# A change to a kernel

A Trainium2 kernel in Tile. Each change is traced through the code before it is run; then its result is given, and at the end why.

## The inputs

From the reference program:

~~~python
kernel_name = 'mk_conv_seq_d4_conv_nhwc64_59bde8'
~~~

The reference program's inputs, by name, type and shape:

~~~text
x: float32 [4, 64, 64, 64]
L0_conv_Wq: float32 [64, 64]
L0_conv_bq: float32 [64]
L0_conv_Wk: float32 [64, 64]
L0_conv_bk: float32 [64]
L0_conv_Wv: float32 [64, 64]
L0_conv_bv: float32 [64]
L0_conv_gamma: float32 [1]
L1_conv_w_theta: float32 [64, 8]
L1_conv_w_phi: float32 [64, 8]
L1_conv_w_g: float32 [64, 32]
L1_conv_w_o: float32 [32, 64]
L1_conv_b_o: float32 [64]
L1_conv_u_theta: float32 [8]
L1_conv_u_phi: float32 [8]
L1_conv_u_g: float32 [32]
L1_conv_u_o: float32 [64]
L1_conv_sigma: float32 []
L2_conv_gn_w: float32 [64]
L2_conv_gn_b: float32 [64]
L2_conv_Wq: float32 [64, 64]
L2_conv_bq: float32 [64]
L2_conv_Wk: float32 [64, 64]
L2_conv_bk: float32 [64]
L2_conv_Wv: float32 [64, 64]
L2_conv_bv: float32 [64]
L2_conv_Wp: float32 [64, 64]
L2_conv_bp: float32 [64]
L3_conv_gamma: float32 [64]
L3_conv_beta: float32 [64]
L3_conv_wq: float32 [64, 64]
L3_conv_bq: float32 [64]
L3_conv_wk: float32 [64, 64]
L3_conv_bk: float32 [64]
L3_conv_wv: float32 [64, 64]
L3_conv_bv: float32 [64]
L3_conv_wp: float32 [64, 64]
L3_conv_bp: float32 [64]
~~~

## The kernel

This version passes the check below. Parts that the changes do not touch are left out, as marked.

~~~python
from contextlib import ExitStack
import concourse.bass as bass
import concourse.tile as tile
from concourse import mybir
from concourse.bass import ds
from concourse.masks import make_identity
FP = mybir.dt.float32
I32 = mybir.dt.int32
AF = mybir.ActivationFunctionType
ALU = mybir.AluOpType
AX = mybir.AxisListType
PSUM = bass.MemoryType.PSUM
SUM_MIN, SUM_MAX = 1e-25, 1e30
def general_path(tc: tile.TileContext, a: dict, out: bass.AP):
    ctx = ExitStack()
    with ctx:
        nc = tc.nc
        x = a["x"]
        B, H, W, C = x.shape
        N = H * W
        P = 128
        NB = N // P
        CH = 1024
        NCH = N // CH
        const = ctx.enter_context(tc.tile_pool(name="const", bufs=1))
        small = ctx.enter_context(tc.tile_pool(name="small", bufs=4))
        xin_p = ctx.enter_context(tc.tile_pool(name="xin", bufs=2))
        xa_p = ctx.enter_context(tc.tile_pool(name="xa", bufs=2))
        qk_p = ctx.enter_context(tc.tile_pool(name="qk", bufs=1))
        v_p = ctx.enter_context(tc.tile_pool(name="v", bufs=2))
        p_p = ctx.enter_context(tc.tile_pool(name="p", bufs=9))
        pt_p = ctx.enter_context(tc.tile_pool(name="pt", bufs=3))
        o_p = ctx.enter_context(tc.tile_pool(name="o", bufs=2))
        ps_s = ctx.enter_context(tc.tile_pool(name="ps_s", bufs=2, space=PSUM))
        ps_t = ctx.enter_context(tc.tile_pool(name="ps_t", bufs=2, space=PSUM))
        ps_o = ctx.enter_context(tc.tile_pool(name="ps_o", bufs=2, space=PSUM))
        def s_tile():
            return ps_s.tile([P, CH], FP, tag="s", name="s")
        def t_tile():
            return ps_t.tile([P, 512], FP, tag="t", name="t")
        def o_tile():
            return ps_o.tile([P, 512], FP, tag="o", name="o")
        def load_x(b):
            t = xin_p.tile([P, NB, C], FP, tag="xin", name="xin")
            half = NB // 2
            src = x[b].rearrange("h w c -> (h w) c").rearrange("(t p) c -> p t c", p=P)
            nc.sync.dma_start(t[:, :half, :], src[:, :half, :])
            nc.sync.dma_start(t[:, half:, :], src[:, half:, :])
            return t
        xin = load_x(0)
        def ctile(shape, name):
            return const.tile(shape, FP, tag=name, name=name)
        def column(dst, src):
            nc.scalar.dma_start(dst, src.rearrange("(c o) -> c o", o=1))
        def rows(dst, src):
            nc.scalar.dma_start(dst, src.partition_broadcast(dst.shape[0]))
# ... lines 57 to 70 left out
        def twice(name, src):
            t = ctile([C, 2, C], name)
            for i in range(2):
                nc.scalar.dma_start(t[:, i, :], src)
            return t.rearrange("p i f -> p (i f)")
        def column_twice(name, src):
            t = ctile([P, 1], name)
            for i in range(2):
                column(t[i * C : (i + 1) * C, :], src)
            return t
# ... lines 81 to 132 left out
            def col(name):
                return ctile([r, 1], f"{name}_{n}")
            def inverse_norm(dst, squares):
                nc.scalar.activation(dst, squares, AF.Sqrt)
                nc.vector.tensor_scalar(dst, dst, 1e-12, None, ALU.add)
                nc.vector.reciprocal(dst, dst)
# ... lines 139 to 171 left out
        def scores(dst, q, blk, k, c, kk, step):
            for i in range(2):
                r = slice(i * step, i * step + kk)
                nc.tensor.matmul(
                    dst[:, ds(i * 512, 512)],
                    q[r, ds(blk * P, P)],
                    k[r, ds(c * CH + i * 512, 512)],
                    start=True, stop=True,
                )
        def project(dst, w, rhs, m, evacuate):
            for c in range(NCH):
                s = s_tile()
                for i in range(2):
                    nc.tensor.matmul(
                        s[:m, ds(i * 512, 512)], w, rhs[:, ds(c * CH + i * 512, 512)],
                        start=True, stop=True,
                    )
                evacuate(c, dst, s)
        def biased(bias):
            def evacuate(c, dst, s):
                if c % 2 == 0:
                    nc.vector.tensor_scalar(dst[:, ds(c * CH, CH)], s, bias, None, ALU.add)
                else:
                    nc.scalar.activation(dst[:, ds(c * CH, CH)], s, AF.Identity, bias=bias)
            return evacuate
        def values(v, w, bias, rhs):
            for g in range(NB // 8):
                t = t_tile().rearrange("p (i f) -> p i f", f=C)
                for i in range(8):
                    nc.tensor.matmul(t[:, i, :], rhs[:, ds((g * 8 + i) * P, P)], w, start=True, stop=True)
                nc.vector.tensor_tensor(
                    v[:, g * 8 : g * 8 + 8, 0:C], t, bias.unsqueeze(1).to_broadcast([P, 8, C]), ALU.add
                )
        def attention(q, k, v, kk, step, nch, d, group, finish):
# ... lines 206 to 209 left out
            def stage_s(u):
                blk, c = divmod(u, nch)
                if c == 0:
                    nms[blk] = small.tile([P, nch], FP, tag=f"nm{nch}", name="nm")
                s = s_tile()
                scores(s, q, blk, k, c, kk, step)
                return s
            def stage_exp(u, s):
                blk, c = divmod(u, nch)
                nm = nms[blk]
                nc.vector.tensor_reduce(nm[:, c : c + 1], s, AX.X, ALU.max, negate=True)
                p = p_p.tile([P, CH], FP, tag="p", name="p")
                nc.scalar.activation(p, s, AF.Exp, bias=nm[:, c : c + 1])
                return p
            def stage_t(u, p):
                pt = pt_p.tile([P, 8, P], FP, tag="pt", name="pt")
                for h in range(2):
                    t = t_tile().rearrange("p (i f) -> p i f", f=P)
                    for i in range(4):
                        nc.tensor.transpose(t[:, i, :], p[:, ds((4 * h + i) * P, P)], ident)
                    if h == 0:
                        nc.vector.tensor_copy(pt[:, 0:4, :], t)
                    else:
                        nc.scalar.copy(pt[:, 4:8, :], t)
                return pt
# ... lines 235 to 248 left out
            def combine(blk, o):
# ... lines 250 to 252 left out
                if i == 0:
                    on[g] = o_p.tile([P, group, d], FP, tag=f"on{d}", name="on")
                if nch == 1:
                    total = o[:, 0, :]
                else:
                    least = small.tile([P, 1], FP, tag="least", name="least")
                    nc.vector.tensor_reduce(least, nm, AX.X, ALU.min)
                    wgt = small.tile([P, nch], FP, tag="wgt", name="wgt")
                    nc.scalar.activation(wgt, nm, AF.Exp, bias=least, scale=-1.0)
                    ow = small.tile([P, nch, d], FP, tag="ow", name="ow")
# ... lines 263 to 265 left out
                    total = small.tile([P, d], FP, tag="total", name="total")
                    nc.vector.tensor_reduce(total, ow.rearrange("p c f -> p f c"), AX.X, ALU.add)
                rz = small.tile([P, 1], FP, tag="rz", name="rz")
# ... lines 269 to 282 left out
        def transposed(o, d, name):
            t = t_tile()
            for i in range(4):
                nc.tensor.transpose(t[:d, ds(i * P, P)], o[:, i, :], ident)
            oT = o_p.tile([d, 512], FP, tag=name, name=name)
            nc.scalar.copy(oT, t[:d, :])
            return oT
        def big(name):
            return qk_p.tile([P, N], FP, tag=name, name=name)
        def xa(name):
            return xa_p.tile([C, N], FP, tag="xa", name=name)
        def layer0(xin):
# ... lines 295 to 303 left out
            v = v_p.tile([P, NB, C + 1], FP, tag="v", name="v0")
            values(v, wv0, bv0, xT)
            acc = [o_tile(), o_tile(), t_tile(), t_tile()]
            LAG = 6
            ps, vs, nms, zs = {}, {}, {}, {}
            for u in range(NB * NCH + LAG):
                if u < NB * NCH:
                    i, c = divmod(u, NCH)
                    if c == 0:
                        nms[i] = small.tile([P, NCH], FP, tag="nm0", name="nm0")
                        zs[i] = small.tile([P, NCH], FP, tag="z0", name="z0")
# ... lines 315 to 318 left out
                    p = ps[u] = p_p.tile([P, CH], FP, tag="p", name="p")
                    nc.scalar.activation(p, s, AF.Exp, bias=nm[:, c : c + 1], accum_out=z[:, c : c + 1])
                    if c == NCH - 1:
                        least = small.tile([P, 1], FP, tag="least", name="least")
                        nc.vector.tensor_reduce(least, nm, AX.X, ALU.min)
                        wgt = small.tile([P, NCH], FP, tag="wgt", name="wgt")
                        nc.scalar.activation(wgt, nm, AF.Exp, bias=least, scale=-1.0)
                        nc.vector.tensor_tensor(z, z, wgt, ALU.mult)
                        rz = small.tile([P, 1], FP, tag="rz", name="rz")
# ... lines 328 to 330 left out
                        vs[i] = o_p.tile([P, NCH, C], FP, tag="vs", name="vs")
# ... lines 332 to 354 left out
        def layer1(x1):
            q, k = big("q"), big("k")
            def plain(c, dst, s):
                (nc.vector.tensor_copy if c % 2 else nc.scalar.copy)(dst[:64, ds(c * CH, CH)], s[:64, :])
            def pooled(c, dst, s):
                nc.vector.tensor_reduce(
                    dst[:96, ds(c * (CH // 4), CH // 4)].rearrange("p (a b) -> p a b", b=W // 2),
                    s[:96, :].rearrange("p (a i b j) -> p a b i j", i=2, b=W // 2, j=2),
                    AX.XY, ALU.max,
                )
            project(q, wth1, x1, 64, plain)
            project(k, wpg1, x1, 96, pooled)
            M = N // 4
            g = v_p.tile([P, M // P, D2 + 1], FP, tag="g", name="g1")
            nc.gpsimd.memset(g[:, :, D2 : D2 + 1], 1.0)
            t = t_tile().rearrange("p (i f) -> p i f", f=D2)
            for i in range(M // P):
                nc.tensor.transpose(t[:, i, :], k[64:96, ds(i * P, P)], ident[64:96, 64:96])
            nc.vector.tensor_copy(g[:, :, 0:D2], t[:, 0 : M // P, :])
            x2 = xa("x2")
            def finish(i, o):
                oT = transposed(o, D2 + 1, "oT1")
                cols = ds(i * 512, 512)
                t = t_tile()
                nc.tensor.matmul(t[:C, :], wo1, oT, start=True, stop=True)
                nc.vector.scalar_tensor_tensor(
                    x2[:, cols], t[:C, :], sigma1, x1[:, cols], ALU.mult, ALU.add
                )
            attention(q, k, g, D8, 32, 1, D2 + 1, 4, finish)
            return x2
        def inverse_deviation(dst, var, eps):
            nc.vector.tensor_scalar(dst, var, eps, None, ALU.add)
            nc.scalar.activation(dst, dst, AF.Sqrt)
            nc.vector.reciprocal(dst, dst)
        def layer2(x2):
            G = C // 2
            xc, sq = big("q"), big("k")
            grouped = lambda ap: ap.rearrange("p (g r) -> p g r", g=G)
            stat = small.tile([C, G], FP, tag="stat2", name="stat2")
            mean = small.tile([C, G], FP, tag="mean2", name="mean2")
# ... lines 395 to 403 left out
            stat = small.tile([C, G], FP, tag="stat2", name="stat2")
# ... lines 405 to 407 left out
            rstd = small.tile([C, G], FP, tag="rstd2", name="rstd2")
            inverse_deviation(rstd, t[:C, :G], 1e-5)
            fac = small.tile([C, C], FP, tag="fac2", name="fac2")
# ... lines 411 to 422 left out
            v = v_p.tile([P, NB, H + 1], FP, tag="v", name="v2")
# ... lines 424 to 450 left out
            def finish(g, o):
                for r in range(2):
                    t = t_tile()
                    rr = slice(r * C, (r + 1) * C)
                    nc.tensor.matmul(t[:C, :], wp2[rr, :], o[rr, :, 0:H], start=True, stop=True)
                    nc.vector.scalar_tensor_tensor(
                        x3v[:, r, 8 * g : 8 * g + 8, :], t[:C, :].rearrange("p (t c) -> p t c", c=H), bp2,
                        x2v[:, r, 8 * g : 8 * g + 8, :], ALU.add, ALU.add,
                    )
            attention(q, k, v, H, H, NCH, H + 1, 8, finish)
            return x3
        def layer3(x3, dst):
            h, sq = xa("h3"), big("k")
            stat = small.tile([C, 1], FP, tag="stat3", name="stat3")
# ... lines 465 to 467 left out
            mean = small.tile([C, 1], FP, tag="mean3", name="mean3")
            nc.vector.tensor_copy(mean, t[:C, 0:1])
            nc.vector.tensor_scalar(h, x3, mean, None, ALU.subtract)
            stat = small.tile([C, 1], FP, tag="stat3", name="stat3")
# ... lines 472 to 474 left out
            fac = small.tile([C, 1], FP, tag="fac3", name="fac3")
# ... lines 476 to 481 left out
            v = v_p.tile([P, NB, C + 1], FP, tag="v", name="v3")
            nc.gpsimd.memset(v[:, :, C : C + 1], 1.0)
            values(v, wv3, bv3, h)
            def finish(g, o):
                oT = transposed(o, C + 1, "oT3")
                t = t_tile().rearrange("p (i f) -> p i f", f=C)
                for i in range(4):
                    nc.tensor.matmul(t[:, i, :], oT[:, ds(i * P, P)], wp3, start=True, stop=False)
                    nc.tensor.matmul(
                        t[:, i, :], h[:, ds((g * 4 + i) * P, P)], ident[:C, :C], start=False, stop=True
                    )
                y = o_p.tile([P, 4, C], FP, tag="y", name="y")
                nc.vector.tensor_copy(y, t[:, 0:4, :])
                nc.sync.dma_start(dst[:, g * 4 : g * 4 + 4, :], y)
# ... lines 496 to 504 left out
def fast_path(tc: tile.TileContext, a: dict, out: bass.AP, bad):
    nc = tc.nc
    x = a["x"]
    B, H, W, C = x.shape
    N = H * W
    P = 128
    W2 = W // 2
    S = N // 2
    NC = S // 512
    NB = N // P
    D8, D2 = C // 8, C // 2
    MID, ALONE, LATE, END = range(4)
    ctx = ExitStack()
    ctx.enter_context(tc.manual_schedule())
    pool = lambda name, bufs, **kw: ctx.enter_context(tc.tile_pool(name=name, bufs=bufs, **kw))
# ... lines 520 to 522 left out
    s_tile = lambda: ps_s.tile([P, 1024], FP, tag="s", name="s")
    acc_tile = lambda: ps_a.tile([P, 512], FP, tag="a", name="acc")
    x_tile = lambda name: x_p.tile([P, S], FP, tag="x", name=name)
    p_tile = lambda: p_p.tile([P, 1024], FP, tag="p", name="p")
    o_tile = lambda name: o_p.tile([P, 512], FP, tag=name, name=name)
    half = lambda i: slice(i * C, (i + 1) * C)
    quarter = lambda q: slice(q * 32, q * 32 + 32)
    chunk = lambda c: ds(c * 512, 512)
    wide = lambda j: ds(j * 1024, 1024)
    every = slice(0, P)
    def tokens(ap):
        return ap.rearrange("(k r) (i w) c -> r w k i c", r=4, i=2)
    def load_x(st, parts=((slice(None), lambda r, i: nc.sync.dma_start),)):
        if "xin" not in st:
            st["xin"] = x_tile("xin").rearrange("p (k i c) -> p k i c", i=2, c=C)
        t = st["xin"]
        src = tokens(x[st["b"]])
        for ks, queue in parts:
            for r in range(4):
                for i in range(2):
                    queue(r, i)(t[r * W2 : (r + 1) * W2, ks, i, :], src[r, :, ks, i, :])
    def ctile(shape, name):
        return const.tile(shape, FP, tag=name, name=name)
    load = [nc.scalar.dma_start, nc.sync.dma_start]
    def column(name, src, reps=2):
        t = ctile([P, 1], name)
        n = P // reps
        for i in range(reps):
            load[0](t[i * n : (i + 1) * n, :], src.rearrange("(c o) -> c o", o=1))
        return t
    def rows(dst, src):
        load[0](dst, src.partition_broadcast(dst.shape[0]))
    def diagonal(name, src):
        t = ctile([P, P], name)
        nc.gpsimd.memset(t, 0.0)
        for i in range(2):
            load[0](t[half(i), half(i)], src)
        return t
    def fourfold(name, src):
        t = ctile([P, P], name)
        for i in range(2):
            for j in range(2):
                load[0](t[half(i), half(j)], src)
        return t
    state = [{"b": b} for b in range(B)]
    scratch = x_tile("scratch")
    form = {}
    def load_bias(n, bq):
        load[0](form[n][1], bq.rearrange("(c o) -> c o", o=1))
    def load_form(n, at, wq, wk):
        w, b = scratch[:, at : at + P].rearrange("p (j f) -> p j f", j=2), scratch[0:C, at + P : at + P + 1]
        load[0](w[0:C, 0, :], wq)
        load[-1](w[0:C, 1, :], wk)
        form[n] = w, b, scratch[0:C, at + P + 1 : at + 3 * P + 1].rearrange("p (j f) -> p j f", j=2)
    idle = scratch[:, 12 * P : 16 * P]
    nc.vector.memset(idle, 0.0)
    def keep_busy(n):
        for _ in range(n):
            nc.tensor.matmul(s_tile()[:, 0:256], idle[:, 0:P], idle[:, 0:256], start=True, stop=True)
    load_form(0, 0, a["L0_conv_Wq"], a["L0_conv_Wk"])
    load[:] = [nc.sync.dma_start]
    load_x(state[0], [(slice(0, 8), lambda r, i: (nc.sync if r < 2 else nc.scalar).dma_start)])
    load_bias(0, a["L0_conv_bq"])
    load_x(state[0], [(slice(8, 16), lambda r, i: nc.sync.dma_start)])
    ident = ctile([P, P], "ident")
    make_identity(nc, ident)
# ... lines 589 to 592 left out
    def twice(dst, src):
        for i in range(2):
            load[0](dst[half(i), :], src)
    def form_transposes(n, t):
        w, b, wT = form[n]
        for j in range(2):
            nc.tensor.transpose(t[0:C, ds(j * C, C)], w[0:C, j, :], ident[0:C, 0:C])
        for i in range(2):
            nc.vector.tensor_copy(wT[:, :, half(i)], t[0:C, 0 : 2 * C].rearrange("p (j f) -> p j f", j=2))
    def form_product(n, t):
        nc.tensor.matmul(t, form[n][2][:, 0, :], form[n][2][:, 1, :], start=True, stop=True)
    def form_bias(n, t):
        nc.tensor.matmul(t, form[n][2][:, 1, :], form[n][1], start=True, stop=True)
    def form_scaled(n, i, t, factor):
        nc.vector.tensor_scalar(blocks[n][i], t, factor, None, ALU.mult)
# ... lines 608 to 612 left out
    NCHECK = B * (NB + 2 + 2 * NC * 8)
    all_z, all_r = ctile([P, NCHECK], "all_z"), ctile([P, NCHECK], "all_r")
    checks = [0]
    def check_columns(n):
        i = checks[0]
        checks[0] += n
        return all_z[:, i : i + n], all_r[:, i : i + n]
    minus_half = ctile([P, W2], "minus_half")
    nc.gpsimd.memset(minus_half, -0.5)
    def inverse_root(dst, src, steps=0):
        n = src.shape[-1]
        nc.gpsimd.tensor_tensor(dst, src, minus_half[:, 0:n], ALU.pow)
        yield from [MID] * steps
        t = small.tile([P, W2], FP, tag="newton", name="newton")[:, 0:n]
        nc.vector.tensor_tensor(t, dst, dst, ALU.mult)
        nc.vector.tensor_tensor(t, t, src, ALU.mult)
        nc.vector.tensor_scalar(t, t, -0.5, 1.5, ALU.mult, ALU.add)
        nc.vector.tensor_tensor(dst, dst, t, ALU.mult)
    now = [0]
    due, before, urgent = {}, {}, []
    later = []
    back = {"gen": iter(()), "at": None, "credit": 0.0, "tempo": 1.0, "alone": -1}
    def background(tempo, *phases):
        def pieces():
            for ph in phases:
                yield from ph
        assert back["at"] is None
        back.update(gen=pieces(), credit=0.0, tempo=tempo)
        back["at"] = next(back["gen"], None)
    def drain():
        while back["at"] is not None:
            while urgent:
                urgent.pop(0)[1]()
            back["at"] = next(back["gen"], None)
    def ready(place):
        at = back["at"]
        if place == LATE and back["alone"] == now[0]:
            return False
        return back["credit"] >= 1.0 and (at == place or place == MID and at == ALONE)
    def advance(place):
        if place == MID and urgent and urgent[0][0] <= now[0]:
            back["alone"] = now[0]
            urgent.pop(0)[1]()
        elif ready(place):
            if back["at"] == ALONE:
                back["alone"] = now[0]
            back["credit"] -= 1.0
            back["at"] = next(back["gen"], None)
    def step(first=None):
        back["credit"] = min(back["credit"] + back["tempo"], 3.0)
        for f in before.pop(now[0], ()):
            f()
        if first is not None:
            first()
        work = due.pop(now[0], [])
        for n, f in enumerate(work[:2]):
            if n == 1:
# ... lines 670 to 681 left out
        advance(END)
        now[0] += 1
    def until(st, *names):
        while not all(n in st for n in names):
            yield MID
    def parts(within, whole):
        if within is None or whole:
            yield slice(0, 512)
            if within is not None:
                within()
        else:
            yield slice(0, 256)
            within()
            yield slice(256, 512)
    def banks(on):
        if on == "both" and now[0] < 2:
            bank = [acc_tile(), acc_tile()]
            return bank, bank
        s = s_tile()
        bank = [s[:, chunk(i)] for i in range(2)]
        return bank if on == "both" else s, bank
    def evacuate(on, dst, src, bias=None):
        if on == "DVE":
            if bias is None:
                nc.vector.tensor_copy(dst, src)
            else:
                nc.vector.tensor_scalar(dst, src, bias, None, ALU.add)
        elif on == "both":
            m = dst.shape[-1] // 2
            evacuate("DVE", dst[:, 0:m], src[0], bias)
            evacuate("ACT", dst[:, m:], src[1], bias)
        elif bias is None:
            nc.scalar.copy(dst, src)
        else:
            nc.scalar.activation(dst, src, AF.Identity, bias=bias)
    def project(on, dst, w, rhs, bias=None, exchanged=False):
        for j in range(NC // 2):
            yield MID
            s, bank = banks(on)
            for i in range(2):
                for e in range(2):
                    nc.tensor.matmul(
                        bank[i][half(e), :], w[half(i), half(e)],
                        rhs[half(i), chunk(2 * j + (1 - e if exchanged else e))], start=True, stop=True,
                    )
            evacuate(on, dst[:, wide(j)], s, bias)
    def swapped(name, t):
        o = x_tile(name)
        for i in range(2):
            nc.sync.dma_start(o[half(i), :], t[half(1 - i), :])
        return o
    def values(v, w, rhs, bias):
        for g in range(2):
            yield MID
            s = s_tile()
            for k in range(8):
                nc.tensor.matmul(s[:, ds(k * P, P)], rhs[:, ds((g * 8 + k) * P, P)], w, start=True, stop=True)
            nc.vector.tensor_tensor(
                v[:, g * 16 : g * 16 + 16, :], s.rearrange("p (k f) -> p k f", f=C),
                bias.unsqueeze(1).to_broadcast([P, 16, C]), ALU.add,
            )
    def transposed(on, st):
        xin = st.pop("xin")
        xT = st["x"] = x_tile("xT")
        for g in range(2):
            yield MID
            s, bank = banks(on)
            for i in range(8):
                nc.tensor.transpose(bank[i // 4][:, ds(i % 4 * P, P)], xin[:, g * 8 + i, :, :].rearrange("p i c -> p (i c)"), ident)
            evacuate(on, xT[:, wide(g)], s)
    def before0(on, st):
        yield from transposed(on, st)
        q = x_tile("q")
        yield from project(on, q, blocks[0][0], st["x"], blocks[0][1])
        st["q"] = q, swapped("q_swapped", q)
        st["v"] = x_tile("v").rearrange("p (j f) -> p j f", f=C)
        yield from values(st["v"], wv0, st["x"], bv0)
    def first_queries(st):
        st["q"] = x_tile("q"), x_tile("q_swapped")
        st["v"] = x_tile("v").rearrange("p (j f) -> p j f", f=C)
        A, col = blocks[0]
        st["todo"] = [project("both", q, A, st["x"], col, exchanged=n == 1) for n, q in enumerate(st["q"])]
        for g in st["todo"]:
            next(g)
        yield from first_half(st)
    def first_half(st):
        for g in st["todo"]:
            yield MID
            next(g)
    def second_half(st, v):
        yield from values(v, wv0, st["x"], bv0)
        for g in st.pop("todo"):
            yield MID
            for _ in g:
                pass
    def layer0(st):
        q, k, v = st.pop("q"), st["x"], st.pop("v")
        pairs = NB * NC // 2
        acc, ps, zs, scaled = {}, {}, {}, {}
        zsum, rz = check_columns(NB)
        def queries(m, i, e):
            c, n = divmod(m // 2, 4)
            return q[(c + i) % 2][half(i), ds(c // 2 * 1024 + m % 2 * 512 + n * P + e * C, C)]
        def first(u):
            m, c = divmod(u, NC)
            if c == 0:
                zs[m] = small.tile([P, NC], FP, tag="z0", name="z0")
            s = s_tile()
            for i in range(2):
                for e in range(2):
                    nc.tensor.matmul(
                        s[half(e), chunk(i)], queries(m, i, e), k[half(i), chunk(c)], start=True, stop=True
                    )
            p = ps[u] = p_tile()
# ... lines 796 to 799 left out
        def scale(t):
            vs = scaled[t] = z_p.tile([P, C], FP, tag="vs", name="vs", bufs=1)
            for e in range(2):
                if 0 <= t - e < pairs:
                    m = 2 * (t - e) // NC
                    nc.scalar.activation(
                        vs[half(e), :], v[half(e), m, :], AF.Copy, scale=rz[half(e), m : m + 1]
                    )
        def add(t, e, n, vs, cols):
            if 0 <= t < pairs:
                m, c = divmod(2 * t + n, NC)
                if m == 0 and e == 0 and c not in acc:
                    acc[c] = acc_tile()
                for i in range(2):
                    nc.tensor.matmul(
                        acc[c][half(i), cols], vs[half(e), :], ps[2 * t + n][half(e), chunk(i)][:, cols],
                        start=(m == 0 and e == 0), stop=(m == NB - 1 and e == 1),
                    )
                    yield
        def adds(t, n, within=None):
            for cols in parts(within, t * 2 < NC or t >= pairs - NC // 2):
                lower, upper = add(t, 0, n, scaled[t], cols), add(t - 1, 1, n, scaled[t], cols)
                for row_tile in (lower, upper) * 3:
                    next(row_tile, None)
            if n == 1:
                del scaled[t]
                for u in (2 * t - 2, 2 * t - 1):
                    ps.pop(u, None)
        def finish(cs):
            xT = st["x"]
            for c in cs:
                nc.vector.scalar_tensor_tensor(xT[:, chunk(c)], acc.pop(c), gamma0, xT[:, chunk(c)], ALU.mult, ALU.add)
            if not acc:
                st["done0"] = True
        start = now[0]
        for t in range(pairs + 1):
            g = start + t + 3
            before.setdefault(g, []).append(lambda t=t: scale(t))
            due.setdefault(g, []).extend([lambda *within, t=t, n=n: adds(t, n, *within) for n in range(2)])
        for g, cs in ((2, (0, 1)), (3, (2, 3))):
            due[start + pairs + g].append(lambda cs=cs: finish(cs))
        for t in range(pairs):
            step(lambda: (first(2 * t), first(2 * t + 1)))
        return start + pairs + 4
    def layer1(on, st, bank):
        yield from until(st, "done0")
        x1 = st["x"]
        th = x_tile("th")
        yield from project(on, th, wth1, x1)
        M = N // 4
        NK = M // P
        rest = x_tile("pg")
        pgs = rest[:, 0 : M // 2], rest[:, M // 2 : M]
        g = rest[:, M : M + NK * 32].rearrange("p (k f) -> p k f", f=32)
        for j in range(NC // 2):
            yield MID
            s = s_tile()
            for i in range(2):
                for d in range(2):
                    nc.tensor.matmul(
                        s[half(d), chunk(i)], wpg1[half(i), :], x1[half(i), chunk(2 * j + d)], start=True, stop=True
                    )
            nc.vector.tensor_reduce(
# ... lines 863 to 865 left out
        for d in range(2):
            nc.sync.dma_start(pgs[1][half(d), :], pgs[0][half(1 - d), :])
        yield MID
        s = s_tile()
# ... lines 870 to 876 left out
        def scores(j, k):
            ss = [s_tile() for e in range(2)]
            n, d = divmod(k, 2)
            for m in range(2):
                for e in range(2):
                    for i in range(2):
                        r = slice((2 * e + i) * 32, (2 * e + i) * 32 + D8)
                        nc.tensor.matmul(
                            ss[e][half(m), chunk(i)], pgs[0 if e == d else 1][r, ds(n * P + m * C, C)],
                            th[r, chunk(2 * j + i)], start=True, stop=True,
                        )
# ... lines 888 to 892 left out
            if k == 1:
                zaccs[j] = x_tile("zacc1").rearrange("p (e f) -> p e f", e=2)
            zs = [ps[j, 0][e] if k == 1 else zaccs[j][:, e, :] for e in range(2)]
            def accumulate():
                for e in range(2):
                    nc.vector.tensor_tensor(zaccs[j][:, e, :], zs[e], pk[e], ALU.add)
# ... lines 899 to 935 left out
        def last(j):
            s = s_tile()
            for e in range(2):
                for i in range(2):
                    nc.tensor.matmul(s[half(i), chunk(e)], wo1[half(e), half(i)], os[j][half(e), :], start=True, stop=True)
            del os[j]
            nc.vector.scalar_tensor_tensor(x1[:, wide(j)], s, bo1, x1[:, wide(j)], ALU.add, ALU.add)
        def finish(j):
            if not bank:
                yield ALONE
            yield from normalise(j)
            yield MID
            yield ALONE
            last(j)
# ... lines 950 to 968 left out
        while end is not None:
            yield at
            at = next(end, None)
            end = end if at is not None else None
        yield from finish(1)
        st["done1"] = True
    def add_quarters(z, sums):
        for r in range(4):
            nc.tensor.matmul(z[quarter(r), :], lanes, sums[:, r, :, :], start=True, stop=True)
    def attention(st, turned_by, arranged, last, not_before, name, final=None):
# ... lines 979 to 981 left out
        def first(u):
            c, j = divmod(u, NB)
            s = s_tile()
            for i in range(2):
                for e in range(2):
                    nc.tensor.matmul(
                        s[half(e), chunk(i)], k[(j + i) % 2][half(i), ds(j // 2 * P + e * C, C)], q[half(i), chunk(c)],
                        start=True, stop=True,
                    )
            p = ps[u] = p_tile()
            nc.scalar.activation(p, s, AF.Exp)
            if j == 1:
                zaccs[c] = z_p.tile([P, 1024], FP, tag="zacc", name="zacc")
# ... lines 995 to 1000 left out
        def turn_blocks(c):
            t = p_tile()
            nc.vector.transpose(t, zaccs.pop(c))
            def sum_blocks():
                zsums[c] = small.tile([P, 32], FP, tag="zsums", name="zsums")
                nc.vector.tensor_reduce(zsums[c], t.rearrange("p (n k) -> p n k", k=32), AX.X, ALU.add)
            later.append(sum_blocks)
# ... lines 1008 to 1030 left out
        def by_query(sums):
            return sums.rearrange("p (i n r) -> p r n i", i=2, n=4)
        def turn(c):
# ... lines 1034 to 1044 left out
            t = os[c] = o_p.tile([P, 2 * 4, C], FP, tag="turned", name="turned")
# ... lines 1046 to 1056 left out
    def before2(on, st):
        x2 = st["x"]
        G = H // 2
        xc, xn = x_tile("xc"), x_tile("xn")
        grouped = lambda ap: ap.rearrange("p (g r) -> p g r", r=S // G)
        small_tile = lambda name: small.tile([P, G], FP, tag=name, name=name)
# ... lines 1063 to 1093 left out
        fac = small.tile([P, G, 2], FP, tag="fac2", name="fac2")
# ... lines 1095 to 1143 left out
    def layer2(st, not_before):
        xv = st["x"].rearrange("p (h g e n) -> p e g n h", h=H, e=2, n=4)
        def last(c, t):
            t = t.rearrange("p (i n) h -> p i n h", i=2)
            s = s_tile()
            for e in range(2):
                for i in range(2):
                    nc.tensor.matmul(
                        s[half(i), ds(e * 512, 256)], wp2[half(e), :], t[half(e), i, :, :], start=True, stop=True
                    )
            for e in range(2):
                x_out = xv[:, e, c, :, :]
                nc.vector.scalar_tensor_tensor(
                    x_out, s[:, ds(e * 512, 256)].rearrange("p (n h) -> p n h", h=H), bp2, x_out, ALU.add, ALU.add
                )
        return attention(st, ident, "p (n i) f -> p n i f", last, not_before, "done2")
    def before3(on, st):
        yield from until(st, "done2")
        h = st["x"]
        col = lambda name: small.tile([P, 1], FP, tag=name, name=name)
        stat = small.tile([P, 2], FP, tag="stat3", name="stat3")
# ... lines 1165 to 1175 left out
        stat = small.tile([P, 2], FP, tag="stat3", name="stat3")
# ... lines 1177 to 1198 left out
        st["k"] = h, swapped("h_swapped", h)
        st["q"] = x_tile("q")
        yield from project(on, st["q"], blocks[3][0], h, blocks[3][1])
        hT, hb = x_tile("hT"), x_tile("hb")
        for g in range(2):
            yield MID
# ... lines 1205 to 1215 left out
    def layer3(st, not_before):
        hb = st.pop("x").rearrange("p (k i f) -> p k i f", i=2, f=C)
        dst = tokens(out[st["b"]])
        def last(c, t):
            ks, i = slice(c // 2 * 8, c // 2 * 8 + 8), c % 2
            nc.vector.tensor_tensor(t, t, hb[:, ks, i, :], ALU.add)
            for r in range(4):
                queue = nc.scalar if c == NC - 1 and st["b"] == B - 1 and r % 2 else nc.sync
                queue.dma_start(dst[r, :, ks, i, :], t[r * W2 : (r + 1) * W2, :, :])
        def final(acc, sums):
            z = acc_tile()[:, 0:8]
# ... lines 1227 to 1232 left out
            t = o_p.tile([P, 2 * 4, C], FP, tag="turned", name="turned")
            ks = slice((NC - 1) // 2 * 8, (NC - 1) // 2 * 8 + 8)
            turned = []
            for m in range(2):
# ... lines 1237 to 1240 left out
                for n in range(2):
                    nc.tensor.matmul(s[:, ds(n * P, P)], o[:, ds(n * P, P)], wv3, start=True, stop=True)
                turned.append(s)
            set_bad = count_bad()
            for m, s in enumerate(turned):
# ... lines 1246 to 1256 left out
            for r in range(4):
                queue = nc.scalar if r % 2 else nc.sync
                queue.dma_start(dst[r, :, ks, (NC - 1) % 2, :], t[r * W2 : (r + 1) * W2, :, :])
        return attention(
            st, wv3, "p (i n) f -> p n i f", last, not_before, "done3", final if st["b"] == B - 1 else None
        )
    def alone(*phases):
        background(1.0, *phases)
        drain()
    s0, s1, s2, s3 = state
    def rest(phase):
        yield MID
        yield from phase
    keep_busy(2)
    form_transposes(0, s_tile())
# ... lines 1272 to 1274 left out
    form_scaled(0, 0, t, 1.0)
    st0 = transposed("both", s0)
    next(st0)
    next(st0)
    t = s_tile()[:, 0:1]
    form_bias(0, t)
    form_scaled(0, 1, t, 1.0)
    keep_busy(1)
    alone(first_queries(s0))
    avg2 = ctile([P, P], "avg2")
    nc.gpsimd.memset(avg2, 1.0 / (2 * N))
    scratch2 = x_tile("scratch2")
    avg16 = scratch2[:, 0:P].rearrange("p (g j) -> p g j", j=D8)
    nc.gpsimd.memset(avg16, 1.0 / (D8 * N))
# ... lines 1289 to 1298 left out
    rows(sigma1, a["L1_conv_sigma"])
    bo1 = column("bo1", a["L1_conv_b_o"])
    gw2, gb2 = ctile([P, C], "gw2"), column("gb2", a["L2_conv_gn_b"])
    rows(gw2, a["L2_conv_gn_w"])
    bqk2, bv2 = ctile([P, 2, C], "bqk2"), ctile([P, H], "bv2")
    rows(bqk2[:, 0, :], a["L2_conv_bq"])
    rows(bqk2[:, 1, :], a["L2_conv_bk"])
    rows(bv2, a["L2_conv_gn_b"])
    bv2c, bp2 = column("bv2c", a["L2_conv_bv"]), column("bp2", a["L2_conv_bp"])
    load_form(3, 4 * P, a["L3_conv_wq"], a["L3_conv_wk"])
    load_bias(3, a["L3_conv_bq"])
# ... lines 1310 to 1315 left out
    rows(bv3, a["L3_conv_bp"])
    g3, b3 = column("g3", a["L3_conv_gamma"]), column("b3", a["L3_conv_beta"])
    wl2 = scratch2[0:C, P : P + 8 * C].rearrange("p (i j f) -> p i j f", i=4, j=2)
    for i, n in enumerate(("Wq", "Wk", "Wv", "Wp")):
# ... lines 1320 to 1327 left out
    spectra = (
        ("theta", [(wth1[:, q * 32 : q * 32 + D8], every, slice(0, D8)) for q in range(4)]),
        ("phi", [(wpg1[:, q * 32 : q * 32 + D8], every, slice(0, D8)) for q in range(2)]),
        ("g", [(wpg1[:, 8:32], every, slice(0, 24)), (wpg1[:, 40:48], every, slice(24, 32))]),
        ("o", [(wo1[quarter(q), half(q % 2)], quarter(q), slice(0, C)) for q in range(4)]),
    )
    at = 10 * C
# ... lines 1335 to 1345 left out
    def constants():
# ... lines 1347 to 1364 left out
        for d in range(2):
            nc.tensor.matmul(t[half(d), 512:513], w2[0:C, 2, :], ones[0:C, 0:1], start=True, stop=True)
        form_product(3, t[:, 128:256])
        form_bias(3, t[:, 513:514])
# ... lines 1369 to 1372 left out
        row_sum = small.tile([P, 1], FP, tag="row_sum", name="row_sum")
# ... lines 1374 to 1377 left out
        for i in range(2):
            nc.vector.tensor_copy(wv3[half(i), half(i)], t[half(i), 256:320])
        nc.vector.tensor_tensor(bv3, bv3, t[:, 320:384], ALU.add)
        def inverse_norm(dst, squares):
            t = columns("squares")
            nc.vector.tensor_scalar(t, squares, 1e-37, None, ALU.max)
            yield from inverse_root(dst, t, 1)
            nc.vector.tensor_tensor(dst, dst, t, ALU.mult)
            nc.vector.tensor_scalar(dst, dst, 1e-12, None, ALU.add)
            nc.vector.reciprocal(dst, dst)
        columns = lambda name: small.tile([P, 4], FP, tag=name, name=name)
        t, sq, rn, rs = columns("t"), columns("sq"), columns("rn"), columns("rs")
        col = lambda tile, i: tile[:, i : i + 1]
        shapes = [a["L1_conv_w_" + n].shape for n, _ in spectra]
        for i, (n, dsts) in enumerate(spectra):
            w, u, s, vb = loaded[n]
            nc.vector.tensor_tensor(u, w, u, ALU.mult)
            nc.vector.tensor_reduce(col(t, i), u, AX.X, ALU.add)
            yield MID
        nc.vector.tensor_tensor(sq, t, t, ALU.mult)
        yield MID
        yield MID
        pt = s_tile()
        for i, (r, d) in enumerate(shapes):
            nc.tensor.matmul(pt[:, i : i + 1], ones[:r, :], sq[:r, i : i + 1], start=True, stop=True)
        yield from inverse_norm(rn, pt[:, 0:4])
        nc.vector.tensor_tensor(t, t, rn, ALU.mult)
        for i, (n, dsts) in enumerate(spectra):
            nc.vector.tensor_scalar(loaded[n][3], ones, col(t, i), None, ALU.mult)
        yield MID
        yield MID
        pt = s_tile()
        for i, (n, dsts) in enumerate(spectra):
            (r, d), (w, u, s, vb) = shapes[i], loaded[n]
            nc.tensor.matmul(pt[:, ds(i * P, d)], vb[:r, :], w[:r, :], start=True, stop=True)
        for i, (n, dsts) in enumerate(spectra):
            d, (w, u, s, vb) = shapes[i][1], loaded[n]
            nc.vector.tensor_copy(s, pt[:, ds(i * P, d)])
            nc.vector.tensor_tensor(u, s, s, ALU.mult)
            nc.vector.tensor_reduce(col(sq, i), u, AX.X, ALU.add)
        yield from inverse_norm(rn, sq)
        for i, (n, dsts) in enumerate(spectra):
            w, u, s, vb = loaded[n]
            nc.vector.tensor_scalar(u, s, col(rn, i), None, ALU.mult)
            nc.vector.tensor_tensor(u, s, u, ALU.mult)
            nc.vector.tensor_reduce(col(rs, i), u, AX.X, ALU.add)
            yield MID
        nc.vector.reciprocal(rs, rs)
        for i, (n, dsts) in enumerate(spectra):
            if n == "o":
                nc.vector.tensor_tensor(col(rs, i), col(rs, i), sigma1, ALU.mult)
            for dst, part, cols in dsts:
                nc.vector.tensor_scalar(dst, loaded[n][0][part, cols], rs[part, i : i + 1], None, ALU.mult)
    def pause(n):
        yield from [MID] * n
    def loads(st):
        yield MID
        load_x(st)
    background(1.0, rest(st0), second_half(s0, s0["v"]), pause(6), constants(), loads(s1), pause(6), before0("DVE", s1), loads(s2))
    layer0(s0)
    drain()
    background(3.0, layer1("DVE", s0, False), before2("DVE", s0))
    free = layer0(s1)
    drain()
    background(3.0, layer1("ACT", s1, True), before0("ACT", s2))
    free = layer2(s0, free)
    drain()
    background(1.0, before2("DVE", s1), loads(s3))
    free = layer0(s2)
    drain()
    background(3.0, layer1("ACT", s2, True), before0("ACT", s3))
    free = layer2(s1, free)
    drain()
    background(1.0, before2("DVE", s2))
    free = layer0(s3)
    drain()
    background(3.0, layer1("ACT", s3, True), before3("ACT", s0))
    free = layer2(s2, free)
    drain()
    background(0.6, before3("ACT", s1))
    free = layer3(s0, free)
    drain()
    background(0.6, before2("ACT", s3))
    free = layer3(s1, free)
    drain()
    background(0.6, before3("ACT", s2))
    free = layer2(s3, free)
    drain()
    background(0.6, before3("ACT", s3))
    free = layer3(s2, free)
    drain()
    count = 2 * 4
    in_range, in_range_r, least = ctile([P, count + 2], "in_range"), ctile([P, count], "in_range_r"), ctile([P, 1], "least")
    def most_in_range():
        assert checks[0] == NCHECK - count
        for i, (seen, bound) in enumerate(((all_z, SUM_MAX), (all_r, 1.0 / SUM_MIN))):
            seen = seen[:, 0 : NCHECK - count]
            nc.vector.tensor_scalar(seen, seen, bound, None, ALU.is_le)
            nc.vector.tensor_reduce(in_range[:, count + i : count + i + 1], seen, AX.X, ALU.min)
    def rest_in_range(z, r):
        assert checks[0] == NCHECK
        nc.gpsimd.tensor_scalar(in_range[:, 0:count], z, SUM_MAX, None, ALU.is_le)
        nc.gpsimd.tensor_scalar(in_range_r, r, 1.0 / SUM_MIN, None, ALU.is_le)
        nc.gpsimd.tensor_tensor(in_range[:, 0:count], in_range[:, 0:count], in_range_r, ALU.mult)
    def count_bad():
        nc.vector.tensor_reduce(least, in_range, AX.X, ALU.min)
        t = acc_tile()
        nc.tensor.matmul(t[0:1, 0:1], least, ones[:, 0:1], start=True, stop=True)
        return lambda: nc.vector.tensor_scalar(bad, t[0:1, 0:1], -1.0, float(P), ALU.mult, ALU.add)
    before.setdefault(now[0] + NC * NB // 2 - 6, []).append(most_in_range)
    layer3(s3, free)
    while due or urgent:
        step()
    assert not later
    ctx.close()
def conv_seq_kernel(tc: tile.TileContext, a: dict, out: bass.AP):
    nc = tc.nc
    with tc.tile_pool(name="flag", bufs=1) as flag:
        bad = flag.tile([1, 1], I32, name="bad")
        fast_path(tc, a, out, bad)
        n_bad = nc.values_load(bad[0:1, 0:1], min_val=0, max_val=128, skip_runtime_bounds_check_because="it is a count of 128 partitions")
        with tc.If(n_bad > 0):
            general_path(tc, a, out)
_INS = [
# ... lines 1502 to 1509 left out
def kernel(**inputs):
    import numpy as _np
    import concourse.bacc as _bacc
    import concourse.tile as _tile
    from concourse import mybir as _mybir
    from concourse.bass_utils import run_bass_kernel_spmd as _run
    nc = _bacc.Bacc("TRN2", target_bir_lowering=False, num_devices=1)
    arrays, args = {}, {}
    for name in _INS:
# ... lines 1519 to 1522 left out
        args[name] = nc.dram_tensor(
# ... lines 1524 to 1526 left out
    out = nc.dram_tensor("out_0_dram", shape, FP, kind="ExternalOutput").ap()
# ... lines 1528 to 1532 left out
~~~

## The check

Each version is built for the chip and then run in the instruction-level simulator with its race detector on. The run must end, and the outputs must be finite and agree with the reference within bounds. A version can fail by a data race, a semaphore race, a deadlock, NaN or inf, wrong values, a read of memory that it has not written, or a refusal by the build. The simulator fills memory that was never written with NaN and refuses most reads of bytes that still belong to an earlier tile. Tile gives a tile its slot at its first write; tiles of one tag take their slots in the order in which the code first writes them, while other ready work may be reordered; a deadlock over slots is found when the kernel is built.

## Change 1, to the kernel above

~~~diff
--- before.py
+++ after.py
@@ -749,8 +749,19 @@
             for i in range(8):
                 nc.tensor.transpose(bank[i // 4][:, ds(i % 4 * P, P)], xin[:, g * 8 + i, :, :].rearrange("p i c -> p (i c)"), ident)
             evacuate(on, xT[:, wide(g)], s)
+    def load_transposed(st, first, rate):
+        xT = st["x"] = []
+        src = x[st["b"]].rearrange("h (i w) c -> i w c h", i=2)
+        def column(n):
+            if n == 0:
+                xT.append(x_tile("xT"))
+            i, w = divmod(n, W2)
+            dst = xT[0][half(i), :].rearrange("c (h w) -> w c h", w=W2)
+            nc.sync.dma_start(dst[w], src[i, w])
+        for n in range(W):
+            before.setdefault(now[0] + first + n // rate, []).append(lambda n=n: column(n))
     def before0(on, st):
-        yield from transposed(on, st)
+        (st["x"],) = st["x"]
         q = x_tile("q")
         yield from project(on, q, blocks[0][0], st["x"], blocks[0][1])
         st["q"] = q, swapped("q_swapped", q)
@@ -1430,19 +1441,19 @@
                 nc.vector.tensor_scalar(dst, loaded[n][0][part, cols], rs[part, i : i + 1], None, ALU.mult)
     def pause(n):
         yield from [MID] * n
-    def loads(st):
-        yield MID
-        load_x(st)
-    background(1.0, rest(st0), second_half(s0, s0["v"]), pause(6), constants(), loads(s1), pause(6), before0("DVE", s1), loads(s2))
+    background(1.0, rest(st0), second_half(s0, s0["v"]), pause(6), constants(), pause(14), before0("DVE", s1))
+    load_transposed(s1, 6, 2)
     layer0(s0)
     drain()
     background(3.0, layer1("DVE", s0, False), before2("DVE", s0))
+    load_transposed(s2, 0, 1)
     free = layer0(s1)
     drain()
     background(3.0, layer1("ACT", s1, True), before0("ACT", s2))
     free = layer2(s0, free)
     drain()
-    background(1.0, before2("DVE", s1), loads(s3))
+    background(1.0, before2("DVE", s1))
+    load_transposed(s3, 0, 1)
     free = layer0(s2)
     drain()
     background(3.0, layer1("ACT", s2, True), before0("ACT", s3))
~~~

### Trace

1. Hunks, in order.
 - Hunk 1 adds `load_transposed(st, first, rate)`. It queues 64 closures in `before`, each issuing one `nc.sync.dma_start` from DRAM `x[b]` into an `x_tile("xT")` (tag "x", [128, 2048] fp32).
 - Hunk 1 also replaces `yield from transposed(on, st)` in `before0` by `(st["x"],) = st["x"]`. That removes one `xin` tile, 16 PE transposes, two "s" PSUM tiles and two evacuations per image for s1 to s3.
 - Hunk 2 deletes `loads`, changes the first background list (`pause(14)`), and calls `load_transposed(s1, 6, 2)`, `(s2, 0, 1)` and `(s3, 0, 1)`.

2. Does the new layout equal the old one?
 - Old: `tokens` maps h = 4k + r and splits W into (i w). `xin` partitions are r*32 + w. Transposing block k puts partition i*64 + c at column k*128 + r*32 + w = h*32 + w.
 - New: `xT[0][half(i), :].rearrange("c (h w) -> w c h", w=W2)` has column h*32 + w, and the source is `"h (i w) c -> i w c h"`.
 - n = 0: i = 0, w = 0, columns 0, 32, ..., 2016 of partitions 0-63, from x[h, 0, c].
 - n = 31: i = 0, w = 31, columns 31 to 2047.
 - n = 32: i = 1, w = 0, partitions 64-127, from x[h, 32, c].
 - n = 63: i = 1, w = 31, from x[h, 63, c].
 - All 2 × 32 × 64 × 64 elements are written once, at the addresses the old transposes gave.

3. Is each DMA's access pattern legal?
 - The destination is `dst[w]`, [64, 64]: dim 0 steps one partition and dim 1 steps 32 elements, ending at 63*32 + 31 = 2047, inside the row. The source [c, h] has steps 1 and W*C = 4096 elements. Both sides are fp32, so there is no cast on the SP queue.
 - The Trainium skill's DMA page says that a non-contiguous last dim lowers to one descriptor per element: 4096 here. The outer size 64 on both sides gives k = 16, so 256 per engine plus the semaphore descriptor, far below 65,535.
 - That costs time but is stated as legal. Whether the builder asks for a special permission for strided DMAs is not stated by any printed line. This stays a residual risk.

4. Names and closures.
 - `lambda n=n: column(n)` binds n. The inner `column` shadows the bias helper only inside `load_transposed`, so later calls such as `column("bo1", ...)` are unaffected.
 - `xT` is a list shared with `st["x"]`. `column(0)` appends the tile, and the one-element unpack in `before0` then succeeds if `column(0)` has run.
 - `loads` has no remaining caller. `transposed` still serves s0, whose `xin` is loaded by `load_x(state[0], ...)`.

5. Could `before0("DVE", s1)` read `xT` before column 63 is issued?
 - `alone` uses `drain`, which does not increment `now`, so `now[0]` = 0 at the call. Column n is due at 6 + n//2: n = 0 at step 6, n = 31 at 21, n = 63 at 37. `step` runs the `before` entries ahead of its other work.
 - Yields ahead of `before0`: `rest(st0)` 1 (the other transposed yields were consumed by two `next(st0)`), `second_half` 2 + 2, and `pause(6)` 6.
 - `constants` shows 4 + 2 + 1 + 2 + 1 + 4 = 14, and its omitted lines can only add to that. `pause(14)` adds 14. The sum is at least 39.
 - Credit starts at 0 and grows by 1.0 per step, and each `advance` costs 1. The 39th advance therefore comes at step 38 at the earliest, after step 37 has issued n = 62 and 63.
 - `project` then yields once more before its first matmul. The margin is thin, but the order holds in program order, and Tile adds the waits from that order.

6. s2 and s3.
 - `layer0(s1)` is called with `now` = 64, and its loop `for t in range(pairs): step(...)` has pairs = 32*4//2 = 64 steps. Columns fall on 64 + n: n = 0 at 64, n = 31 at 95, n = 63 at 127, the last step.
 - `before0("ACT", s2)` belongs to the next background, created after `drain()`. All 64 columns precede it.
 - s3 is the same around `layer0(s2)`. Nothing in `before` is left behind.
 - In these phases `background(...)` advances to its first yield before `load_transposed` is called, but those lists hold other images' phases, so the list in `st["x"]` is not touched.

7. Do the 64 DMAs into one tile race with each other or with readers?
 - Their destinations are disjoint. If the tracker treats interleaved columns as overlapping, it serializes them, which costs time only.
 - The readers include `project`, `values` and layer 0's scores, all later in program order and tracked on the tile. Writes by two DMAs on one queue are not ordered by issue, and here the order comes from Tile's semaphores. The reads cover bytes that all have a writer.

8. Slots of tag "x": can the earlier allocation jam?
 - Phase 1: `xT` of s1 is taken at step 6, beside scratch, s0's x, q, q_swapped and v, and scratch2: 7 live. The old code reached 9 at `loads(s2)`.
 - Phase `layer0(s1)`: xT2 replaces the old xin2 one for one, and it is first written before `th`, as xin2 was.
 - Phase `layer0(s2)`: xT3 is now live during `before2(s1)`, whereas old xin3 came after it. Live: s0.x, s1.x, s2's x, q, q_swapped and v, and xT3, which is 7, plus `before2`'s tiles (at least xc and xn, with q, k or v in omitted lines), about 11 or 12.
 - In the old code `layer2(s1)` beside `before0("ACT", s3)` held s0.x, s1.x, s2.x, about four attention tiles, and xin3, xT3, q, q_swapped and v: about 12.
 - The pool's `bufs` line and `before2`'s body are left out, so this does not close exactly, but the new peak does not visibly exceed the old one.

9. What left with the removed blocks?
 - The transposes' waits on `xin` go with their data. The "s" PSUM tag only loses tiles. No surviving reader depends on the removed evacuation.
 - SP also carries `swapped` and `pgs` DMAs, and these can sit behind slow column loads. Those loads wait on an x slot and on earlier DMAs, not on later SP work, so delay is what follows.

10. Weighing. Layout, bounds, descriptor counts and program order all check out. The riskiest access is `project` on s1's `xT`. It is closed by `pause(14)` giving at least 39 yields against `6 + n // rate`, whose maximum is 37. What remains open is the hidden `bufs` of the x pool and a possible builder objection to element-wise DMAs. The forecast is that the version passes, slowly.

Verdict before the run: it passes the check (chance of passing: 68 in 100).

### Result

The version passed the check. It also gave the right result on a Trainium2 chip.

## Why change 1 passed

A near version read memory that it had not written, or went out of bounds:

~~~text
RuntimeError: Attempt to read data for sbuf tensor xT_483 (id: 70) accessed memory that's partially uninitialized
~~~

From that version to this one:

~~~diff
--- before.py
+++ after.py
@@ -1442,6 +1442,6 @@
     def pause(n):
         yield from [MID] * n
-    background(1.0, rest(st0), second_half(s0, s0["v"]), pause(6), constants(), pause(6), before0("DVE", s1))
-    load_transposed(s1, 8, 2)
+    background(1.0, rest(st0), second_half(s0, s0["v"]), pause(6), constants(), pause(14), before0("DVE", s1))
+    load_transposed(s1, 6, 2)
     layer0(s0)
     drain()
~~~

The riskiest place is the count that separates the last column load from the first read of s1's `xT`. In `load_transposed(s1, 6, 2)`, column n is issued at step `6 + n // 2`, so n = 63 goes out at step 37.

The printed yields ahead of `before0` are 1 (`rest`), 4 (`second_half`), 6 (`pause(6)`), 14 (`constants`) and 14 (`pause(14)`): 39 at least. The background earns 1.0 credit per step and each resumption spends 1.0. On the printed yields the 39th resumption therefore comes at step 38 at the earliest and only unpacks `xT`. On that count the first matmuls of `project` are the 40th, at step 39 at the earliest. `step` also runs its `before` entries first. With all writes earlier in program order, Tile adds the waits.

The near version had `pause(6)` and `load_transposed(s1, 8, 2)`. Its printed yields come to 31, and n = 63 goes out at step 39. On the printed yields the first `project` piece can run at step 31, when only n = 0 to 47 are issued; half 1 still lacks n = 48 to 63. The message calls `xT_483` "partially uninitialized", which fits; that `project` was the reader is likely, as the message names none.

The rule comes from code and message: every column must be issued before the first read.

The trace in hindsight. The forecast was right. Step 5 decided it, with 39 yields against a last column at step 37, and it named the risk that broke the near version. The result settles two doubts of steps 3 and 8: the build accepted the element-wise DMAs, and the x slots sufficed although `bufs` is left out. Step 5 rested partly on left-out lines of `constants` and `step`; hidden yields could only widen its margin. Step 8's peak of "about 11 or 12" was an estimate over left-out bodies.

To carry over. When loads paced by a step counter replace a load that sat in the same piece list as its reader, compare the step of the last load with the earliest step of the first read, counting every yield between.
